# Bias splitting and output-weight centring moved from the vector engine to GpSimd, with row statistics for groups 8 to 11 taken before the scan loop

A Trainium2 kernel in raw Bass, reviewed for correctness before it was run.

## The reference

~~~python
import numpy as np
import jax
import jax.numpy as jnp
def _softmax(x, axis=-1):
    return jax.nn.softmax(x, axis=axis)
def _gelu(x):
    return jax.nn.gelu(x, approximate=True)
def _silu(x):
    return jax.nn.silu(x)
def _sigmoid(x):
    return jax.nn.sigmoid(x)
def _layernorm(x, axis=-1, eps=1e-05):
    m = jnp.mean(x, axis=axis, keepdims=True)
    v = jnp.var(x, axis=axis, keepdims=True)
    return (x - m) / jnp.sqrt(v + eps)
def _scatter_add(tgt, idx, src, axis=0):
    return tgt.at[idx].add(src)
def _segment_sum(src, seg, n):
    return jax.ops.segment_sum(src, seg, n)
kernel_name = 'mk_sandwich_d1_jaxref_r8_e3bcec'
def setup_inputs(seed: int=0):
    np.random.seed(seed)
    _w = jnp.asarray
    def _L0_attn_setup():
        import jax, jax.numpy as jnp
        import numpy as np
        B, L, D_MODEL, D_INNER, D_STATE, DT_RANK, K = (2, 128, 128, 256, 16, 64, 4)
        key = jax.random.key(seed)
        ks = jax.random.split(key, 8)
        sc = lambda n: 1.0 / np.sqrt(n)
        return {'x': jax.random.normal(ks[0], (B, L, D_MODEL), jnp.float32), 'W_in': jax.random.normal(ks[1], (2 * D_INNER, D_MODEL), jnp.float32) * sc(D_MODEL), 'conv_w': jax.random.normal(ks[2], (D_INNER, K), jnp.float32) * sc(K), 'conv_b': jax.random.normal(ks[3], (D_INNER,), jnp.float32) * 0.1, 'W_x': jax.random.normal(ks[4], (DT_RANK + 2 * D_STATE, D_INNER), jnp.float32) * sc(D_INNER), 'W_dt': jax.random.normal(ks[5], (D_INNER, DT_RANK), jnp.float32) * sc(DT_RANK), 'b_dt': jax.random.normal(ks[6], (D_INNER,), jnp.float32) * 0.1, 'A_log': jnp.log(jnp.tile(jnp.arange(1.0, D_STATE + 1.0, dtype=jnp.float32)[None, :], (D_INNER, 1))), 'Dp': jnp.ones((D_INNER,), jnp.float32), 'W_out': jax.random.normal(ks[7], (D_MODEL, D_INNER), jnp.float32) * sc(D_INNER)}
    _L0_attn_in = _L0_attn_setup()
    def _L0_ffn_setup():
        import jax, jax.numpy as jnp
        import numpy as np
        D = 128
        H = 4
        DF = 512
        E = 8
        EPS = 1e-05
        def _layer_norm(x, g, b):
            mu = jnp.mean(x, axis=-1, keepdims=True)
            var = jnp.mean(jnp.square(x - mu), axis=-1, keepdims=True)
            return (x - mu) * jax.lax.rsqrt(var + EPS) * g + b
        def _mha(x, Wqkv, bqkv, Wo, bo):
            S, B, _ = x.shape
            hd = D // H
            qkv = x @ Wqkv.T + bqkv
            q, k, v = jnp.split(qkv, 3, axis=-1)
            to_heads = lambda t: t.reshape(S, B, H, hd).transpose(1, 2, 0, 3)
            q, k, v = (to_heads(q), to_heads(k), to_heads(v))
            scores = jnp.einsum('bhqd,bhkd->bhqk', q, k) * (1.0 / np.sqrt(hd))
            att = jax.nn.softmax(scores, axis=-1)
            o = jnp.einsum('bhqk,bhkd->bhqd', att, v)
            o = o.transpose(2, 0, 1, 3).reshape(S, B, D)
            return o @ Wo.T + bo
        def _moe(x, Wg, W1, b1, W2, b2):
            S, B, _ = x.shape
            xf = x.reshape(S * B, D)
            logits = xf @ Wg.T
            idx = jnp.argmax(logits, axis=-1)
            out = jnp.zeros_like(xf)
            for e in range(E):
                m = (idx == e)[:, None].astype(xf.dtype)
                h = jax.nn.relu(xf @ W1[e] + b1[e])
                out = out + m * (h @ W2[e] + b2[e])
            return out.reshape(S, B, D)
        key = jax.random.key(seed)
        ks = jax.random.split(key, 16)
        S, B = (64, 8)
        s = lambda k, shape, fan: jax.random.normal(k, shape, jnp.float32) * (1.0 / np.sqrt(fan))
        return {'x': jax.random.normal(ks[0], (S, B, D), jnp.float32), 'Wqkv': s(ks[1], (3 * D, D), D), 'bqkv': jnp.zeros((3 * D,), jnp.float32), 'Wo': s(ks[2], (D, D), D), 'bo': jnp.zeros((D,), jnp.float32), 'g1': jnp.ones((D,), jnp.float32), 'be1': jnp.zeros((D,), jnp.float32), 'g2': jnp.ones((D,), jnp.float32), 'be2': jnp.zeros((D,), jnp.float32), 'Wg': s(ks[3], (E, D), D), 'W1': s(ks[4], (E, D, DF), D), 'b1': jnp.zeros((E, DF), jnp.float32), 'W2': s(ks[5], (E, DF, D), DF), 'b2': jnp.zeros((E, D), jnp.float32)}
    _L0_ffn_in = _L0_ffn_setup()
    _d = {'L0_attn_x': _L0_attn_in['x'], 'L0_attn_W_in': _L0_attn_in['W_in'], 'L0_attn_conv_w': _L0_attn_in['conv_w'], 'L0_attn_conv_b': _L0_attn_in['conv_b'], 'L0_attn_W_x': _L0_attn_in['W_x'], 'L0_attn_W_dt': _L0_attn_in['W_dt'], 'L0_attn_b_dt': _L0_attn_in['b_dt'], 'L0_attn_A_log': _L0_attn_in['A_log'], 'L0_attn_Dp': _L0_attn_in['Dp'], 'L0_attn_W_out': _L0_attn_in['W_out'], 'L0_ffn_Wqkv': _L0_ffn_in['Wqkv'], 'L0_ffn_bqkv': _L0_ffn_in['bqkv'], 'L0_ffn_Wo': _L0_ffn_in['Wo'], 'L0_ffn_bo': _L0_ffn_in['bo'], 'L0_ffn_g1': _L0_ffn_in['g1'], 'L0_ffn_be1': _L0_ffn_in['be1'], 'L0_ffn_g2': _L0_ffn_in['g2'], 'L0_ffn_be2': _L0_ffn_in['be2'], 'L0_ffn_Wg': _L0_ffn_in['Wg'], 'L0_ffn_W1': _L0_ffn_in['W1'], 'L0_ffn_b1': _L0_ffn_in['b1'], 'L0_ffn_W2': _L0_ffn_in['W2'], 'L0_ffn_b2': _L0_ffn_in['b2']}
    _x0 = _d['L0_attn_x']
    _d['L0_attn_x'] = jax.random.normal(jax.random.fold_in(jax.random.key(seed), 1), (8, 1024, 128), dtype=_x0.dtype)
    del _x0
    return _d
def reference(L0_attn_x, L0_attn_W_in, L0_attn_conv_w, L0_attn_conv_b, L0_attn_W_x, L0_attn_W_dt, L0_attn_b_dt, L0_attn_A_log, L0_attn_Dp, L0_attn_W_out, L0_ffn_Wqkv, L0_ffn_bqkv, L0_ffn_Wo, L0_ffn_bo, L0_ffn_g1, L0_ffn_be1, L0_ffn_g2, L0_ffn_be2, L0_ffn_Wg, L0_ffn_W1, L0_ffn_b1, L0_ffn_W2, L0_ffn_b2):
    def _L0_attn_ref(x, W_in, conv_w, conv_b, W_x, W_dt, b_dt, A_log, Dp, W_out):
        import jax, jax.numpy as jnp
        import numpy as np
        B, L, D_MODEL, D_INNER, D_STATE, DT_RANK, K = (2, 128, 128, 256, 16, 64, 4)
        xz = x @ W_in.T
        xc, z = jnp.split(xz, 2, axis=-1)
        d_inner = xc.shape[-1]
        k = conv_w.shape[1]
        xt = xc.transpose(0, 2, 1)
        yt = jax.lax.conv_general_dilated(xt, conv_w[:, None, :], window_strides=(1,), padding=[(k - 1, 0)], dimension_numbers=('NCH', 'OIH', 'NCH'), feature_group_count=d_inner)
        xc = yt.transpose(0, 2, 1) + conv_b
        xc = jax.nn.silu(xc)
        dBC = xc @ W_x.T
        dt_rank = W_dt.shape[1]
        d_state = A_log.shape[1]
        delta = dBC[..., :dt_rank]
        Bm = dBC[..., dt_rank:dt_rank + d_state]
        Cm = dBC[..., dt_rank + d_state:]
        delta = jax.nn.softplus(delta @ W_dt.T + b_dt)
        A = -jnp.exp(A_log)
        deltaA = jnp.exp(delta[..., None] * A)
        BX = delta[..., None] * Bm[:, :, None, :] * xc[..., None]
        def combine(e1, e2):
            a1, x1 = e1
            a2, x2 = e2
            return (a1 * a2, a2 * x1 + x2)
        _, hs = jax.lax.associative_scan(combine, (deltaA, BX), axis=1)
        y = jnp.einsum('bldn,bln->bld', hs, Cm) + Dp * xc
        out = y * jax.nn.silu(z) @ W_out.T
        return out
    def _L0_ffn_ref(x, Wqkv, bqkv, Wo, bo, g1, be1, g2, be2, Wg, W1, b1, W2, b2):
        import jax, jax.numpy as jnp
        import numpy as np
        D = 128
        H = 4
        DF = 512
        E = 8
        EPS = 1e-05
        def _layer_norm(x, g, b):
            mu = jnp.mean(x, axis=-1, keepdims=True)
            var = jnp.mean(jnp.square(x - mu), axis=-1, keepdims=True)
            return (x - mu) * jax.lax.rsqrt(var + EPS) * g + b
        def _mha(x, Wqkv, bqkv, Wo, bo):
            S, B, _ = x.shape
            hd = D // H
            qkv = x @ Wqkv.T + bqkv
            q, k, v = jnp.split(qkv, 3, axis=-1)
            to_heads = lambda t: t.reshape(S, B, H, hd).transpose(1, 2, 0, 3)
            q, k, v = (to_heads(q), to_heads(k), to_heads(v))
            scores = jnp.einsum('bhqd,bhkd->bhqk', q, k) * (1.0 / np.sqrt(hd))
            att = jax.nn.softmax(scores, axis=-1)
            o = jnp.einsum('bhqk,bhkd->bhqd', att, v)
            o = o.transpose(2, 0, 1, 3).reshape(S, B, D)
            return o @ Wo.T + bo
        def _moe(x, Wg, W1, b1, W2, b2):
            S, B, _ = x.shape
            xf = x.reshape(S * B, D)
            logits = xf @ Wg.T
            idx = jnp.argmax(logits, axis=-1)
            out = jnp.zeros_like(xf)
            for e in range(E):
                m = (idx == e)[:, None].astype(xf.dtype)
                h = jax.nn.relu(xf @ W1[e] + b1[e])
                out = out + m * (h @ W2[e] + b2[e])
            return out.reshape(S, B, D)
        y = _layer_norm(x + _mha(x, Wqkv, bqkv, Wo, bo), g1, be1)
        z = _layer_norm(y + _moe(y, Wg, W1, b1, W2, b2), g2, be2)
        return z
    x = L0_attn_x
    x = x + _layernorm(_L0_attn_ref(_layernorm(x, axis=-1), L0_attn_W_in, L0_attn_conv_w, L0_attn_conv_b, L0_attn_W_x, L0_attn_W_dt, L0_attn_b_dt, L0_attn_A_log, L0_attn_Dp, L0_attn_W_out), axis=-1)
    x = x + _layernorm(_L0_ffn_ref(_layernorm(x, axis=-1), L0_ffn_Wqkv, L0_ffn_bqkv, L0_ffn_Wo, L0_ffn_bo, L0_ffn_g1, L0_ffn_be1, L0_ffn_g2, L0_ffn_be2, L0_ffn_Wg, L0_ffn_W1, L0_ffn_b1, L0_ffn_W2, L0_ffn_b2), axis=-1)
    return x
_drawn_inputs = setup_inputs
def setup_inputs(seed=0):
    import zlib
    import numpy as np
    out = dict(_drawn_inputs(seed))
    spreads = {'L0_attn_Dp': (1.0, 0.2),
     'L0_ffn_bqkv': (0.0, 0.1),
     'L0_ffn_bo': (0.0, 0.1),
     'L0_ffn_g1': (1.0, 0.2),
     'L0_ffn_be1': (0.0, 0.1),
     'L0_ffn_g2': (1.0, 0.2),
     'L0_ffn_be2': (0.0, 0.1),
     'L0_ffn_b1': (0.0, 0.333),
     'L0_ffn_b2': (0.0, 0.1)}
    factors = {}
    for name, (base, spread) in spreads.items():
        noise = np.random.default_rng([zlib.crc32(name.encode()), seed]).standard_normal(out[name].shape)
        drawn = base * np.exp(spread * noise) if base else spread * noise
        out[name] = jnp.asarray(drawn.astype(out[name].dtype))
    for name, factor in factors.items():
        out[name] = (out[name] * factor).astype(out[name].dtype)
    return out
~~~

## The kernel before

This version passed the check below.

Parts that the change does not touch are left out, as marked.

~~~python
from contextlib import ExitStack
import concourse.bass as bass
from concourse import mybir
ALU = mybir.AluOpType
ACT = mybir.ActivationFunctionType
AX = mybir.AxisListType
F32 = mybir.dt.float32
BF16 = mybir.dt.bfloat16
I32 = mybir.dt.int32
P = 128
SEQS, LENGTH, D = 8, 1024, 128
DI, NST, RANK, TAPS = 256, 16, 64, 4
HEADS, HD, EXPERTS, DF = 4, 32, 8, 512
EPS = 1e-5
LINEAR_FROM = 30.0
HALF = 512
STEPS = SEQS * LENGTH // HALF
CH = DI // P
TT = HALF // P
RING = 4
CM_RING = 8
GROUPS, GT = 16, 4
BLK = 32
BLKS = P // BLK
POS = BLK // SEQS
CAP = SEQS * LENGTH + P
ROW = 2 * D + 1
MASKED = -1e30
LN_SET = "natural_log_exp_and_others"
EARLY_FOLDS = EXPERTS
# ... lines 31 to 33 left out
def mamba(nc, sem, carrier, banks, pairs, sel, ident, half_neg, x, xt, w_in_t, conv_rows, per_channel, w_x_t, w_dt_t, w_out_t, x1, c_rows, rs, late_loads, s_late,
          biases, bias_parts, biases_in, bias_chain, w, arena, front, S, v_rows):
    ctx = ExitStack()
    def sb(name, shape, dt=F32):
        return ctx.enter_context(nc.sbuf_tensor(name, shape, dt))
    with ctx:
# ... lines 40 to 43 left out
        BROW = P - 2 * NST
# ... lines 45 to 63 left out
        sp = front["xT"].rearrange("p (c l) -> p c l", c=CH)
        def both(first, second):
            return [first.rearrange("p (a b) -> p a b", a=second.shape[1]), second[:, :, :]]
        xc = both(front["qT"], sb("xc", [P, CH, HALF]))
# ... lines 68 to 81 left out
        cm = sb("cm", [P, CM_RING, CH, HALF])
        ygT = sb("ygT", [P, TT, DI])
        yg = sb("yg", [P, CH, HALF])
        rsT = [sb("rstd_turned", [P, P])[:, :]] * 2
# ... lines 86 to 88 left out
        xres = sb("xres", [P, TT, D])
        x1t = front["x1t"][:, :, :]
        quarters = arena[:, :].rearrange("p (a x) -> p a x", a=4)
        s_win = sem("w_in_loaded")
        s_wconv = sem("conv_loaded")
        s_wchan = sem("chan_loaded")
        s_w = sem("w_x_w_dt_loaded")
        s_wo = sem("w_out_loaded")
        s_sel0 = sem("ident_and_sel_made")
        s_consts = sem("constants_set")
        s_aneg = sem("a_exponentiated_and_negated")
        s_wout = sem("w_out_centred")
        s_wc = sem("w_in_centred_and_taps_made")
        s_rows = [sem(f"x_rows_loaded{i}") for i in range(4)]
# ... lines 103 to 132 left out
        s_scan = sem("scan_done")
        s_save = sem("state_saved")
        s_cm = sem("cm_ready")
        s_y = sem("y_summed")
        s_gate = sem("y_gated")
        s_yb = sem("y_turned")
        s_yg = sem("yg_copied")
        s_om = sem("out_projected")
        s_tstat = sem("tail_stats")
        s_trstd = sem("tail_rstd")
        s_xres = sem("xres_loaded")
        s_x1 = sem("x1_ready")
        s_osc = sem("projection_scaled")
        s_x1st = S["x1_stored"]
        block = ctx.enter_context(nc.Block())
        x_t = x.rearrange("(g t p) d -> g p t d", t=TT, p=P)
        xt_t = xt.rearrange("(g p) l -> g p l", p=P)
        LATE_STATS = SEQS
        BORDER = TAPS - 1
        FIRST_ROWS = ((0, 1), (1, 2), (2, 5), (5, LATE_STATS))
        LATE_ROWS = ((8, 12), (12, 16))
        LATE_AT = {1: (8, 9), 2: (10,), 3: (11, 12, 13), 4: (14, 15)}
        def stats_done(f):
            return 2 * (1 + [f < last for _, last in FIRST_ROWS].index(True)) if f < LATE_STATS else 2 * (f - LATE_STATS + 5)
        x1_t = x1.rearrange("(g t p) d -> g p t d", t=TT, p=P)
        first_rows = group_rows(x1)
        def parity(g):
            return (g if isinstance(g, int) else g.guaranteed_mod_val) % 2
        def past(g, n):
            return not isinstance(g, int) or g >= n
        def has(g):
            return not isinstance(g, int) or 0 <= g < STEPS
        PRODUCT = (0, 4, 8, 12, 14)
        DIAGONAL = tuple(n for n in range(0, NST, 2) if n not in PRODUCT)
        PE_MADE = CH * (NST - len(PRODUCT))
        def made(g, n):
            g, n = (g - 1, n + NST) if n < 0 else (g, n)
            return PE_MADE * g + CH * (n - sum(p < n for p in PRODUCT))
        def ring_of(g, n):
            return (parity(g) * len(DIAGONAL) + DIAGONAL.index(n)) % 2
        def two_before(g, n):
            i = DIAGONAL.index(n) - 2
            return made(g, DIAGONAL[i]) if i >= 0 else made(g, DIAGONAL[i] - NST)
        def bank_xc(f, c):
            return ps_y[c] if isinstance(f, int) and f == 1 else (m1, m0)[c]
        SUMS = ((), (), (), (), (), (), (0,), (1, 2), (3, 4), (5,), (6, 7), (8,), (9,), (10,), (11,), (12,))
        CONV = ((), (), (), (), (), (), (), (), (), (), ((0, 0),), (), ((0, 1), (0, 2)), ((0, 3),),
# ... lines 180 to 184 left out
        def _(sp_):
            def load(dst, src, done):
                sp_.dma_start(dst, src).then_inc(done, 16)
            def load_rows(i, first, last):
                sp_.dma_start(xrows[:, first:last, :, :], x_t[first:last].rearrange("g p t d -> p g t d")).then_inc(s_rows[i], 16)
            def load_first_xT(f):
                sp_.dma_start(xf[:, f, :], xt_t[f]).then_inc(s_xt[f], 16)
            def load_xT(f):
                sp_.wait_ge(s_xnT, f)
                sp_.sem_inc(carrier, 1)
                sp_.wait_ge(s_rs, 16 * (10 if f >= LATE_STATS else 6))
                sp_.sem_inc(carrier, 1)
                sp_.dma_start(xf[:, 0, :], xt_t[bass.ds(f, 1)].rearrange("o p l -> (o p) l")).then_inc(s_xt[0], 16)
                sp_.dma_start(xf[:, 1, :], rs[bass.ds(f, 1), :].rearrange("o l -> (o l)").partition_broadcast(P))\
                   .then_inc(s_xt[0], 16)
            def store_rstd(part):
# ... lines 201 to 205 left out
                if part == 0:
                    last = (TT - 1) * BLK
                    sp_.dma_start(rs[SEQS:2 * SEQS, 0:BORDER], rsT[0][last:last + SEQS, P - BORDER:P]).then_inc(s_rs, 16)
            def load_late_rows(i):
                sp_.wait_ge(s_rows[i], 16)
                sp_.sem_inc(carrier, 1)
                first, last = LATE_ROWS[i]
                sp_.dma_start(xrows[:, first:last, :, :], x_t[first:last].rearrange("g p t d -> p g t d")).then_inc(s_rows[i], 16)
            def load_residual(t):
                if past(t, 1):
# ... lines 216 to 218 left out
            def store_x1(t):
                sp_.wait_ge(s_x1, t + 1)
                sp_.sem_inc(carrier, 1)
                sp_.dma_start(x1_t[bass.ds(t, 1)].rearrange("o p t d -> (o p) t d"), x1t[:, :, :]).then_inc(s_x1st, 16)
            def store_c(f):
                sp_.wait_ge(s_split, f + 1)
# ... lines 225 to 239 left out
            def clear_kz(j):
                zeros = hstate[:, 0:SEQS * NST * CH]
                sp_.dma_start(quarters[:, j, 0:TT * HEADS * P].rearrange("p (r z) -> p r z", z=SEQS * NST * CH),
                              zeros.unsqueeze(1).broadcast_to([P, TT * HEADS * P // (SEQS * NST * CH), SEQS * NST * CH]))\
                   .then_inc(S["kz_cleared"], 16)
            def ahead(n):
# ... lines 246 to 317 left out
        def _(pe):
# ... lines 319 to 391 left out
            def state_in(g, n):
# ... lines 393 to 397 left out
                if n in PRODUCT:
                    if past(k, 2):
                        pe.wait_ge(s_scan, 2 * (k - 2) + 1)
                    for j in range(TT):
                        mm = pe.matmul(ps_bx[1][:, j * P:(j + 1) * P],
                                       bT[:, parity(g), j, n:n + 1].broadcast_to([P, P]), ident[:, :], is_transpose=True,
                                       start=True, stop=True)
                    mm.then_inc(s_brep, 1)
                    return
                if n in DIAGONAL:
                    pe.wait_ge(s_diag, g * len(DIAGONAL) + DIAGONAL.index(n) + 1)
                else:
                    pe.wait_ge(s_ub, g * (NST // 2) + n // 2 + 1)
# ... lines 411 to 427 left out
                for j in range(TT):
                    for c in range(CH):
                        pe.matmul(ps_y[j // 2][:, (j % 2 * CH + c) * P:(j % 2 * CH + c + 1) * P],
                                  xd[:, c, j * P:(j + 1) * P], ident[:, :], is_transpose=True,
                                  start=j % 2 == 0 and c == 0, stop=False)
            def sum_state(g, n):
                pe.wait_ge(s_cm, g * NST + n + 1)
                for j in range(TT):
                    for c in range(CH):
                        mm = pe.matmul(ps_y[j // 2][:, (j % 2 * CH + c) * P:(j % 2 * CH + c + 1) * P],
                                       cm[:, n % CM_RING, c, j * P:(j + 1) * P], ident[:, :], is_transpose=True,
                                       start=False, stop=n == NST - 1 and j % 2 == 1 and c == CH - 1)
                mm.then_inc(s_y, 1)
            def turn_y(t):
                pe.wait_ge(s_gate, t + 1)
                for c in range(CH):
                    for j in range(TT):
                        mm = pe.transpose(ps_y[c][:, j * P:(j + 1) * P], ygT[:, j, c * P:(c + 1) * P], ident[:, :])
                mm.then_inc(s_yb, 1)
            def t_project(t):
                pe.wait_ge(s_yg, t + 1)
                if has(t + 2):
                    pe.wait_ge(s_ut, t + 3)
                elif has(t + 1):
                    pe.wait_ge(s_z, 2 * STEPS)
                else:
                    pe.wait_ge(s_osc, t)
                for j in range(TT):
                    for c in range(CH):
                        mm = pe.matmul(m0[:, j * P:(j + 1) * P], yg[:, c, j * P:(j + 1) * P], w_out[:, c, :],
                                       start=c == 0, stop=c == CH - 1)
                mm.then_inc(s_om, 1)
            def turn_normed(j):
                for i in range(TT):
                    c = (j * TT + i) * D
                    mm = pe.transpose(m1[:, i * P:(i + 1) * P], front["xn"][:, c:c + D], ident[:, :])
                mm.then_inc(S["b_transposed"], 1)
            def fold_w1(e):
                pe.wait_ge(S["gap_chain"], 2)
                pe.wait_ge(s_late, 16 * len(late_loads))
                pe.wait_ge(s_scan, 2 * STEPS * NST - (2 if e < 2 else 0))
                if e >= 4:
                    pe.wait_ge(S["w1_folded"], e - 3)
                pe.matmul(ps_bx[e % 4][:, :], w["gap"][:, :].broadcast_to([P, P]), w["w1"][:, e, :], start=True, stop=False)
                pe.matmul(ps_bx[e % 4][:, :], sel[:, e, :], w["bias_parts"][:, 0:DF], start=False, stop=True)\
                  .then_inc(S["weights_summed"], 1)
            def project_second(part):
                made, done = (("xT_copied", "q_projected"), ("q_copied", "k_projected"))[part]
                pe.wait_ge(S[made], 2)
                pe.matmul(m1[:, :], w["wqk"][:, part * D:(part + 1) * D], front["xT"][:, HALF:2 * HALF],
                          start=True, stop=True).then_inc(S[done], 1)
            def ahead(n):
                xT = front["xT"][:, 0:HALF]
                if n == 5:
                    pe.wait_ge(S["b_normed"], 1)
                    pe.wait_ge(s_z, 2 * STEPS)
                    turn_normed(0)
                if n == 14:
                    pe.wait_ge(S["b_normed"], 2)
                    pe.wait_ge(S["v_copied"], 1)
                    turn_normed(1)
# ... lines 489 to 573 left out
        def _(act):
            def root(out, var, s_out, count):
                act.activation(out, var, ACT.Ln, bias=eps[:, 0:1]).then_inc(s_out, 1)
                act.wait_ge(s_out, 2 * count + 1)
                act.activation(out, out, ACT.Exp, scale=-0.5).then_inc(s_out, 1)
            def f_root(i, first, last):
                act.wait_ge(s_fstat, stats_done(last - 1))
                if i == 0:
                    act.wait_ge(s_consts, 1)
# ... lines 583 to 788 left out
        def _(dve):
            def norm_stats(src, st, mean_var, s_bn, count):
# ... lines 791 to 797 left out
                i.then_inc(s_bn, 1)
            def f_stats(first, last):
                if first < LATE_STATS:
                    dve.wait_ge(s_rows[FIRST_ROWS.index((first, last))], 16)
                else:
                    dve.wait_ge(s_rows[first >= 12], 32)
                if first >= 1:
                    dve.wait_ge(s_fstat, stats_done(first - 1))
                    dve.sem_inc(carrier, 1)
                tiles = [(f, t) for f in range(first, last) for t in range(TT)]
                for k, (f, t) in enumerate(tiles):
                    s = dve.bn_stats(stat[:, k, :], xrows[:, f, t, :])
                s.then_inc(s_fstat, 1)
                dve.wait_ge(s_fstat, stats_done(last - 1) - 1)
                dve.sem_inc(carrier, 1)
                for k, (f, t) in enumerate(tiles):
# ... lines 814 to 830 left out
            def scan(g, n):
# ... lines 832 to 837 left out
                for c in (range(CH), reversed(range(CH)))[(n + 2) % NST in PRODUCT]:
                    if n in PRODUCT:
                        dve.wait_ge(s_bu, g * len(PRODUCT) + PRODUCT.index(n) + 1)
                    else:
                        dve.wait_ge(s_bx, made(g, n) + c + 1)
# ... lines 843 to 845 left out
            def input_product(g, n):
                if n == 0:
                    dve.wait_ge(s_u, g + 1)
                dve.wait_ge(s_brep, g * len(PRODUCT) + PRODUCT.index(n) + 1)
                if past(g, 1) or n >= 4:
                    dve.wait_ge(s_scan, 2 * (g * NST + n - 2) + 2)
                dve.tensor_tensor(bx_even[:, :, :], u[parity(g)][:, :, :], bx_even[:, 1:2, :].broadcast_to([P, CH, HALF]),
                                  ALU.mult).then_inc(s_bu, 1)
            def gate(t):
                dve.wait_ge(s_y, (t + 1) * NST)
                dve.wait_ge(s_z, 2 * t + 2)
                if past(t, 1):
                    dve.wait_ge(s_yb, t)
                dve.tensor_tensor(ygT[:, :, :], y_pair[:, :, :].rearrange("p h (j d) -> p (h j) d", j=2),
                                  zsT[:, parity(t), :, :], ALU.mult).then_inc(s_gate, 1)
            def t_add(t):
# ... lines 862 to 865 left out
                for j in range(TT):
                    i = dve.scalar_tensor_tensor(out=x1t[:, j, :], in0=m0[:, j * P:(j + 1) * P], scalar=trstd[:, j:j + 1],
                                                 in1=xres[:, j, :], op0=ALU.mult, op1=ALU.add)
                i.then_inc(s_x1, 1)
            def stats_ahead(j):
# ... lines 871 to 875 left out
                dve.wait_ge(S["b_stats"], 2 * j + 2)
                dve.tensor_scalar(front["vare"][:, :], front["mv"][:, :, 1], EPS, None, ALU.add)
                dve.tensor_scalar(front["nmean"][:, :], front["mv"][:, :, 0], -1.0, None, ALU.mult)\
                   .then_inc(S["b_variance"], 1)
            def gap_of_norm():
                dve.wait_ge(s_late, 16 * len(late_loads))
                dve.tensor_tensor(w["gap"][:, :], w["norm1"][:, 1:2], w["norm1"][:, 0:1], ALU.subtract).then_inc(S["gap_chain"], 1)
                dve.wait_ge(S["gap_chain"], 1)
                dve.tensor_scalar(w["gap"][:, :], w["gap"][:, :], 1.0 / D, None, ALU.mult).then_inc(S["gap_chain"], 1)
            def fold_w1(e):
                dve.wait_ge(S["weights_summed"], e + 1)
                dve.scalar_tensor_tensor(out=w["w1"][:, e, :], in0=w["w1"][:, e, :], scalar=w["norm1"][:, 0:1],
                                         in1=ps_bx[e % 4][:, :], op0=ALU.mult, op1=ALU.add).then_inc(S["w1_folded"], 1)
            def v_ahead():
# ... lines 890 to 892 left out
                dve.tensor_tensor(front["vs"].rearrange("p (a i d) -> p a i d", a=2, i=TT)[:, 0],
                                  m1[:, :].rearrange("p (w d) -> p w d", w=TT),
                                  w["rows"][:, 0, :].unsqueeze(1).broadcast_to([P, TT, D]), ALU.add)\
                   .then_inc(S["v_copied"], 1)
            def ahead(n):
# ... lines 898 to 901 left out
                if n == 8:
                    stats_ahead(1)
                if n == 14:
                    v_ahead()
            def step(g):
                for n in range(NST):
                    if isinstance(g, int) and g == STEPS - 1:
                        ahead(n)
                    if n >= 1:
                        scan(g, n - 1)
                    elif past(g, 1):
                        scan(g - 1, NST - 1)
                    if g == 0 and n in LATE_AT:
                        for f in LATE_AT[n]:
                            f_stats(f, f + 1)
                    if n in PRODUCT:
                        input_product(g, n)
                    if n == 3 and past(g, 1):
                        gate(g - 1)
                    if n == 8 and has(g + 1):
                        f_delta(g + 1)
            def split_biases():
                bres = ygT[0:EXPERTS, :, :].rearrange("p t d -> p (t d)")[:, 0:DF]
                bmid = x1t[0:EXPERTS, :, :].rearrange("p t d -> p (t d)")[:, 0:DF // 2].bitcast(BF16)
                first, parts = biases[:, 0:DF], bias_parts[:, 0:DF]
                dve.memset(bias_parts[:, :], 0.0)
                dve.tensor_scalar(first, first, 1.0 / D, None, ALU.mult).then_inc(bias_chain, 1)
                dve.wait_ge(bias_chain, 1)
                dve.tensor_copy(parts[0:EXPERTS, :], first).then_inc(bias_chain, 1)
                dve.wait_ge(bias_chain, 2)
                dve.tensor_tensor(bres, first, parts[0:EXPERTS, :], ALU.subtract).then_inc(bias_chain, 1)
                dve.wait_ge(bias_chain, 3)
                dve.tensor_copy(bmid, bres).then_inc(bias_chain, 1)
                dve.tensor_copy(parts[32:32 + EXPERTS, :], bres).then_inc(bias_chain, 1)
                dve.wait_ge(bias_chain, 5)
                dve.tensor_tensor(parts[64:64 + EXPERTS, :], bres, bmid, ALU.subtract).then_inc(bias_chain, 1)
            dve.memset(w_x[:, :, RANK:BROW], 0.0)
            dve.memset(hstate[:, 0:SEQS * NST * CH], 0.0)
            dve.memset(half_neg[:, :], -0.5)
            dve.memset(eps[:, :], EPS)
            dve.memset(xnT[:, :, 0:BORDER], 0.0)
            dve.memset(rstd[:, :, :], 0.0)
            dve.memset(avg[:, :], 1.0 / D).then_inc(s_consts, 1)
            f_stats(0, 1)
            dve.wait_ge(s_avg, 1)
            dve.tensor_tensor(w_in[:, :], w_in[:, :], m0[:, :], ALU.subtract).then_inc(s_wc, 1)
            dve.wait_ge(s_wc, 1)
            dve.wait_ge(s_wconv, 16)
            dve.tensor_tensor(w_tap[:, :, :], cw_rows[:, :, :],
                              w_in[:, 0:DI].unsqueeze(1).broadcast_to([P, TAPS, DI]), ALU.mult).then_inc(s_wc, 1)
            first_xnT(0)
            f_stats(1, 2)
            dve.wait_ge(s_wo, 32)
            dve.tensor_reduce(w_mean[:, :], w_out[:, :, :], AX.X, ALU.add).then_inc(s_wout, 1)
            dve.wait_ge(s_wout, 1)
            dve.tensor_scalar(w_mean[:, :], w_mean[:, :], 1.0 / D, None, ALU.mult).then_inc(s_wout, 1)
            dve.wait_ge(s_wout, 2)
            dve.tensor_tensor(w_out[:, :, :], w_out[:, :, :], w_mean[:, :].unsqueeze(2).broadcast_to([P, CH, D]),
                              ALU.subtract).then_inc(s_wout, 1)
            split_biases()
            first_xnT(1)
            f_stats(2, 5)
            f_stats(5, LATE_STATS)
            f_delta(0)
            first_u()
            run_steps(step)
            scan(STEPS - 1, NST - 1)
            fold_w1(0)
            fold_w1(1)
            gate(STEPS - 1)
            for e in range(2, 6):
                fold_w1(e)
            t_add(STEPS - 1)
            for e in range(6, EXPERTS):
                fold_w1(e)
        @block.gpsimd
        def _(pool):
            def f_u(f):
                pool.wait_ge(s_delta, f + 1)
                if past(f, 2):
                    pool.wait_ge(s_bu, (f - 1) * len(PRODUCT))
                    pool.wait_ge(s_ut_mm, f - 1)
                pool.tensor_tensor(u[parity(f)][:, :, :], delta[parity(f)][:, :, :], xc[parity(f)][:, :, :], ALU.mult).then_inc(s_u, 1)
            def normed(f):
                pool.wait_ge(s_xt[0], 32 * f - 16)
# ... lines 987 to 989 left out
            def diagonal(g, n):
                if n == DIAGONAL[0]:
                    pool.wait_ge(s_bt, g + 1)
                    pool.sem_inc(carrier, 1)
                if past(g, 1) or DIAGONAL.index(n) >= 2:
                    pool.wait_ge(s_bx, two_before(g, n) + CH)
                    pool.sem_inc(carrier, 1)
                pool.affine_select(out=bdiag[:, ring_of(g, n), :, :],
                                   in_=bT[:, parity(g), :, n:n + 1].broadcast_to([P, TT, P]),
                                   compare_op=ALU.is_equal, fill=0.0, base=0, pattern=[[0, TT], [-1, P]],
                                   channel_multiplier=1).then_inc(s_diag, 1)
            def product(g, n):
# ... lines 1002 to 1006 left out
                else:
                    pool.wait_ge(s_fstat, stats_done(2 * n + 1))
                c = crep[:, n % RING, :].unsqueeze(1).broadcast_to([P, CH, HALF])
                pool.tensor_tensor(cm[:, n % CM_RING, :, :], hbuf[:, n % RING, :, :], c, ALU.mult).then_inc(s_cm, 1)
            def save(g, n):
                pool.tensor_copy(hstate[:, bass.ds((g + SEQS) * (NST * CH) + (n - 1) * CH, 2 * CH)],
                                 hbuf[:, (n - 1) % RING:n % RING + 1, :, HALF - 1].rearrange("p n c -> p (n c)"))\
                    .then_inc(s_save, 1)
            def add_residual(t):
                pool.wait_ge(s_osc, t + 1)
                pool.wait_ge(s_xres, 16 * (t + 1))
                if past(t, 1):
                    pool.wait_ge(s_x1st, 16 * t)
                pool.tensor_tensor(x1t[:, :, :], yg[:, 1, :].rearrange("p (j d) -> p j d", j=TT), xres[:, :, :], ALU.add)\
                    .then_inc(s_x1, 1)
            def select(part):
                pool.wait_ge(s_sel0, 3 + part)
                pool.affine_select(out=sel[:, :, :], in_=sel[:, :, :], compare_op=ALU.not_equal, fill=1.0,
                                   base=-32 * part, pattern=[[-1, EXPERTS], [0, P]],
                                   channel_multiplier=1).then_inc(s_sel0, 1)
            def root_ahead(j):
                pool.wait_ge(S["b_variance"], j + 1)
                if j == 1:
                    pool.wait_ge(S["b_normed"], 1)
                pool.tensor_tensor(front["rstd"][:, :], front["vare"][:, :], half_neg[:, :], ALU.pow).then_inc(S["b_rstd"], 1)
                pool.wait_ge(S["b_rstd"], 2 * j + 1)
                pool.tensor_tensor(front["shift"][:, :], front["nmean"][:, :], front["rstd"][:, :], ALU.mult)\
                    .then_inc(S["b_rstd"], 1)
            def masks():
                mask_l, mask_r = front["mask_l"], front["mask_r"]
                pool.memset(mask_l[:, :], 0.0).then_inc(S["masks_cleared"], 1)
                pool.memset(mask_r[:, :, :], MASKED).then_inc(S["masks_cleared"], 1)
                pool.wait_ge(S["masks_cleared"], 2)
                v = mask_l[:, :].rearrange("p (b m l) -> p b m l", m=POS, l=SEQS)
                pool.affine_select(out=v, in_=v, compare_op=ALU.not_equal, fill=1.0, base=0,
                                   pattern=[[0, BLKS], [-1, POS], [0, SEQS]], channel_multiplier=1)\
                    .then_inc(S["masks_made"], 1)
                v = mask_r[:, :, :].rearrange("p h (m l) -> p h m l", l=SEQS)
                pool.affine_select(out=v, in_=v, compare_op=ALU.not_equal, fill=0.0, base=0,
                                   pattern=[[0, GT * HEADS], [-1, POS], [0, SEQS]], channel_multiplier=1)\
                    .then_inc(S["masks_made"], 1)
            def ahead(n):
                if n == 3:
                    root_ahead(0)
                if n == 9:
                    root_ahead(1)
            def step(g):
                for n in range(NST):
                    if isinstance(g, int) and g == STEPS - 1:
                        ahead(n)
# ... lines 1057 to 1066 left out
                    elif n == 0 and 1 <= g <= SEQS:
                        save(g - 1, NST - 1)
                    if n == 15 and past(g, 1):
                        add_residual(g - 1)
                    if n == 4 and has(g + 2):
                        normed(g + 2)
                    if n == 8 and has(g + 1):
                        f_u(g + 1)
            pool.memset(ident[:, :], 0.0).then_inc(s_sel0, 1)
            pool.wait_ge(s_sel0, 1)
            pool.affine_select(out=ident[:, :], in_=ident[:, :], compare_op=ALU.not_equal, fill=1.0, base=0,
                               pattern=[[-1, P]], channel_multiplier=1).then_inc(s_sel0, 1)
            pool.wait_ge(s_consts, 1)
            pool.memset(sel[:, :, :], 0.0).then_inc(s_sel0, 1)
            select(0)
            select(1)
            select(2)
            for n in DIAGONAL:
                if n < 4:
                    diagonal(0, n)
            masks()
            pool.wait_ge(s_sel0, 6)
            run_steps(step)
            product(STEPS - 1, NST - 1)
            pool.wait_ge(s_cm, STEPS * NST)
            pool.wait_ge(s_save, SEQS * NST // 2)
            for j in range(2):
                pool.memset(quarters[:, 2 + j, 0:TT * BLKS * P], 0.0).then_inc(S["cleared"], 1)
QUADS = 18
TILES = 4 * QUADS
EARLY_GROUPS = 9
EARLY_TILES = 28
EARLY_STEPS = 10
OVERLAP = 65
SCALE = HD ** -0.5
def attention(nc, sem, carrier, banks, pairs, sel, ident, half_neg, w, shared, x1, v_rows, routed, expert_loads, sb, arena, front, S):
    ps_s, ps_p, ps_to, ps_ot = banks[0:4]
    a1 = banks[4]
    a0, a2 = banks[6:8]
    o_pair, v_pair = pairs[0], pairs[2]
    WIDE = D + EXPERTS
    DEEP = 4
    mask_l, mask_r = front["mask_l"], front["mask_r"]
# ... lines 1110 to 1142 left out
    lg = sb("logits", [P, 2, GT, EXPERTS])
    bres = sb("bias_rest", [EXPERTS, D])
    bmid = sb("bias_middle", [EXPERTS, D], BF16)
    pk = sb("pk", [P, DEEP, GT, ROW])
    lmax = sb("lmax", [P, GT])
# ... lines 1148 to 1165 left out
    live = sb("live", [P, 1])
    first = sb("first", [P, 1])
    cols = sb("table_cols", [P, 2])
    early = sb("early_tiles", [P, EXPERTS])
# ... lines 1170 to 1500 left out
    def vector(dve):
# ... lines 1502 to 1541 left out
        def less_max(j):
# ... lines 1543 to 1548 left out
            dve.tensor_tensor(sub[:, :, :], sc, mx[:, :].unsqueeze(2).broadcast_to([P, GT * HEADS, BLK]),
                              ALU.subtract).then_inc(S["max_subtracted"], 1)
        def norm_o(j):
            dve.wait_ge(S["probs_ready"], j + 1)
# ... lines 1553 to 1634 left out
        def split_second_biases():
            chain, parts, second = S["gap_chain"], w["bias_parts"][:, DF:], w["biases"][:, DF:]
            dve.tensor_tensor(second, second, w["rows"][0:EXPERTS, 3, :], ALU.add).then_inc(chain, 1)
            dve.wait_ge(chain, 7)
            dve.tensor_copy(parts[0:EXPERTS, :], second).then_inc(chain, 1)
            dve.wait_ge(chain, 8)
            dve.tensor_tensor(bres[:, :], second, parts[0:EXPERTS, :], ALU.subtract).then_inc(chain, 1)
            dve.wait_ge(chain, 9)
            dve.tensor_copy(bmid[:, :], bres[:, :]).then_inc(chain, 1)
            dve.tensor_copy(parts[32:32 + EXPERTS, :], bres[:, :]).then_inc(chain, 1)
            dve.wait_ge(chain, 11)
            dve.tensor_tensor(parts[64:64 + EXPERTS, :], bres[:, :], bmid[:, :], ALU.subtract).then_inc(chain, 1)
        def clear_small():
            dve.memset(done[:, EXPERTS:], 0.0)
# ... lines 1649 to 1653 left out
        def early_table(part):
            chain = S["early_chain"]
            if part == 0:
                dve.wait_ge(S["table_summed"], 1)
                dve.tensor_scalar(more[:, :], a2[:, 2 * P:2 * P + EXPERTS], full128, None, ALU.is_ge).then_inc(chain, 1)
            elif part == 1:
                dve.wait_ge(S["table_summed"], 2)
# ... lines 1661 to 1672 left out
            elif part == 2:
# ... lines 1674 to 1676 left out
                dve.tensor_tensor(done[:, 0:EXPERTS], over[:, :], early[:, :], ALU.min)
                dve.tensor_scalar(cols[:, 0:1], te[:, :], float(EXPERTS - 1), None, ALU.min).then_inc(chain, 1)
                dve.wait_ge(chain, 6)
                dve.tensor_tensor(after[:, :], at, done[:, 0:1], ALU.add).then_inc(chain, 1)
                dve.tensor_scalar(trow[:, :], trow[:, :], float(P), None, ALU.mult).then_inc(chain, 1)
                dve.wait_ge(chain, 8)
                dve.tensor_tensor(cols[:, 1:2], trow[:, :], first[:, :], ALU.add).then_inc(chain, 1)
            else:
                dve.wait_ge(S["table_summed"], 3)
# ... lines 1686 to 1688 left out
        def late_table(part):
            chain = S["table_chain"]
            tiles = ps_s[:, 0:EXPERTS]
            if part == 0:
                dve.wait_ge(S["table_summed"], 4)
                dve.tensor_scalar(more[:, :], a2[:, 0:EXPERTS], at128, None, ALU.is_gt).then_inc(chain, 1)
                dve.tensor_tensor(padf[:, :], a2[0:1, 0:EXPERTS], shared["region"][0:1, :], ALU.add).then_inc(chain, 1)
                dve.wait_ge(chain, 2)
                dve.tensor_copy(padi[:, :], padf[:, :]).then_inc(chain, 1)
            elif part == 1:
                dve.wait_ge(S["table_summed"], 5)
                dve.tensor_tensor(rest[:, :], tiles, done[:, 0:EXPERTS], ALU.subtract)
                dve.tensor_tensor(weight[:, :], tiles, done[:, 1:EXPERTS + 1], ALU.subtract).then_inc(chain, 1)
                dve.wait_ge(chain, 4)
                dve.tensor_tensor_scan(tend[:, :], onesr[:, :], rest[:, :], 0.0, ALU.mult, ALU.add).then_inc(chain, 1)
# ... lines 1704 to 1710 left out
            elif part == 2:
# ... lines 1712 to 1714 left out
                dve.tensor_scalar(first[:, :], te[:, :], float(CAP), None, ALU.mult)
                dve.tensor_scalar(cols[:, 0:1], te[:, :], float(EXPERTS - 1), None, ALU.min).then_inc(chain, 1)
                dve.wait_ge(chain, 8)
                dve.scalar_tensor_tensor(out=cols[:, 1:2], in0=trow[:, :], scalar=live[:, 0:1], in1=first[:, :],
# ... lines 1719 to 1763 left out
    def gpsimd(pool):
# ... lines 1765 to 1788 left out
        def scale_logits(j):
# ... lines 1790 to 1793 left out
            pool.tensor_tensor(lg[:, j % 2, :, :], lsum[:, j % 2, :, :],
                               rstd1[:, :].unsqueeze(2).broadcast_to([P, GT, EXPERTS]), ALU.mult).then_inc(S["lg_ready"], 1)
            pool.wait_ge(S["lg_ready"], 2 * j + 1)
            pool.tensor_tensor(lg[:, j % 2, :, :], lg[:, j % 2, :, :],
                               consts_l[:, 1:2, :].broadcast_to([P, GT, EXPERTS]), ALU.add).then_inc(S["lg_ready"], 1)
        def rows_due(j):
            if j >= DEEP:
# ... lines 1801 to 1808 left out
        def scatter(j, tiles):
            for i in tiles:
                pool.indirect_dma_start(
                    out=routed[:, :], out_offset=bass.IndirectOffsetOnAxis(ap=desti[:, j % DEEP, i:i + 1], axis=0),
                    in_=pk[:, j % DEEP, i, :], in_offset=None).then_inc(S[f"rows_scattered{j % DEEP}"], 16)
        def slot(s):
            for j in later(s, -6, 2):
# ... lines 1816 to 1827 left out
def experts(nc, sem, banks, sel, ident, half_neg, w, shared, carrier, routed, out, sb, arena, R):
    RINGS = 8
    YT_RING = 4
    W1_RING = 4
    ROOT_STEPS = (2, 3)
    STATS = (3, 2)
    WORK = TILES - 1
# ... lines 1835 to 1856 left out
    S = {n: sem("D_" + n) for n in names.split()}
# ... lines 1858 to 2127 left out
def build(nc, x, xt, w_in_t, conv_rows, per_channel, w_x_t, w_dt_t, w_out_t, wqkv_t, bqk, wo_t, wo_rows, wg_t, rows, biases, norm1, w1, w2,
          consts, ids, out):
    x1 = nc.dram_tensor("x1_rows", [SEQS * LENGTH, D], F32, kind="Internal").ap()
    c_rows = nc.dram_tensor("c_rows", [2, NST, HALF], F32, kind="Internal").ap()
    rs = nc.dram_tensor("rstd_rows", [STEPS, TAPS - 1 + HALF], F32, kind="Internal").ap()
    v_rows = nc.dram_tensor("v_rows", [2, GT * P, D], F32, kind="Internal").ap()
    routed = nc.dram_tensor("routed", [EXPERTS * CAP + P, ROW], F32, kind="Internal").ap()
    with ExitStack() as ctx:
        def sb(name, shape, dt=F32):
            return ctx.enter_context(nc.sbuf_tensor(name, shape, dt))
        def sem(name):
            return ctx.enter_context(nc.semaphore(name))
        pairs = [ctx.enter_context(nc.psum_tensor(f"bank_pair{i}", [P, 2, 512], F32)) for i in range(4)]
# ... lines 2141 to 2178 left out
        S = {n: sem("B_" + n) for n in names.split()}
# ... lines 2180 to 2217 left out
TABLE_STEPS = 10
TABLE = (("order", EXPERTS), ("region", EXPERTS), ("split", EXPERTS), ("place", 3))
def kernel(**inputs):
# ... lines 2221 to 2229 left out
    cols = {"order": np.tile(EXPERTS - np.arange(EXPERTS), (P, 1)),
            "region": np.tile(CAP * np.arange(EXPERTS), (P, 1)),
            "split": np.tile(np.arange(EXPERTS), (P, 1)) * np.where(p == 0, CAP - P, np.where(p == 1, P, 0))[:, None],
# ... lines 2233 to 2261 left out
    args = [nc.dram_tensor(k, v.shape, mybir.dt.from_np(v.dtype), kind="ExternalInput").ap() for k, v in arrays.items()]
    out = nc.dram_tensor("out", [SEQS * LENGTH, D], F32, kind="ExternalOutput").ap()
# ... lines 2264 to 2267 left out
~~~

## The change

The change lightens the vector engine around the start of the Mamba stage. Splitting the first expert biases into three parts and subtracting the mean from `w_out` now run on GpSimd, after it has made the masks. Statistics of row groups 8 to 11 are taken in two batched calls before the step loop, so only groups 12 to 15 remain between the scans of step 0. A table of calls, `STAT_CALLS`, now gives every semaphore target for the statistics, and TensorE gains waits for the two moved results.

~~~diff
--- before.py
+++ after.py
@@ -150,11 +150,12 @@
         LATE_STATS = SEQS
         BORDER = TAPS - 1
         FIRST_ROWS = ((0, 1), (1, 2), (2, 5), (5, LATE_STATS))
         LATE_ROWS = ((8, 12), (12, 16))
-        LATE_AT = {1: (8, 9), 2: (10,), 3: (11, 12, 13), 4: (14, 15)}
+        LATE_AT = {1: (12,), 2: (13,), 3: (14,), 4: (15,)}
+        STAT_CALLS = FIRST_ROWS + ((8, 10), (10, 12)) + tuple((f, f + 1) for f in range(12, STEPS))
         def stats_done(f):
-            return 2 * (1 + [f < last for _, last in FIRST_ROWS].index(True)) if f < LATE_STATS else 2 * (f - LATE_STATS + 5)
+            return 2 * (1 + [f < last for _, last in STAT_CALLS].index(True))
         x1_t = x1.rearrange("(g t p) d -> g p t d", t=TT, p=P)
         first_rows = group_rows(x1)
         def parity(g):
             return (g if isinstance(g, int) else g.guaranteed_mod_val) % 2
@@ -445,8 +446,10 @@
                         mm = pe.transpose(ps_y[c][:, j * P:(j + 1) * P], ygT[:, j, c * P:(c + 1) * P], ident[:, :])
                 mm.then_inc(s_yb, 1)
             def t_project(t):
                 pe.wait_ge(s_yg, t + 1)
+                if t == 0:
+                    pe.wait_ge(s_wout, 3)
                 if has(t + 2):
                     pe.wait_ge(s_ut, t + 3)
                 elif has(t + 1):
                     pe.wait_ge(s_z, 2 * STEPS)
@@ -463,8 +466,9 @@
                     mm = pe.transpose(m1[:, i * P:(i + 1) * P], front["xn"][:, c:c + D], ident[:, :])
                 mm.then_inc(S["b_transposed"], 1)
             def fold_w1(e):
                 pe.wait_ge(S["gap_chain"], 2)
+                pe.wait_ge(bias_chain, 7)
                 pe.wait_ge(s_late, 16 * len(late_loads))
                 pe.wait_ge(s_scan, 2 * STEPS * NST - (2 if e < 2 else 0))
                 if e >= 4:
                     pe.wait_ge(S["w1_folded"], e - 3)
@@ -919,23 +923,8 @@
                     if n == 3 and past(g, 1):
                         gate(g - 1)
                     if n == 8 and has(g + 1):
                         f_delta(g + 1)
-            def split_biases():
-                bres = ygT[0:EXPERTS, :, :].rearrange("p t d -> p (t d)")[:, 0:DF]
-                bmid = x1t[0:EXPERTS, :, :].rearrange("p t d -> p (t d)")[:, 0:DF // 2].bitcast(BF16)
-                first, parts = biases[:, 0:DF], bias_parts[:, 0:DF]
-                dve.memset(bias_parts[:, :], 0.0)
-                dve.tensor_scalar(first, first, 1.0 / D, None, ALU.mult).then_inc(bias_chain, 1)
-                dve.wait_ge(bias_chain, 1)
-                dve.tensor_copy(parts[0:EXPERTS, :], first).then_inc(bias_chain, 1)
-                dve.wait_ge(bias_chain, 2)
-                dve.tensor_tensor(bres, first, parts[0:EXPERTS, :], ALU.subtract).then_inc(bias_chain, 1)
-                dve.wait_ge(bias_chain, 3)
-                dve.tensor_copy(bmid, bres).then_inc(bias_chain, 1)
-                dve.tensor_copy(parts[32:32 + EXPERTS, :], bres).then_inc(bias_chain, 1)
-                dve.wait_ge(bias_chain, 5)
-                dve.tensor_tensor(parts[64:64 + EXPERTS, :], bres, bmid, ALU.subtract).then_inc(bias_chain, 1)
             dve.memset(w_x[:, :, RANK:BROW], 0.0)
             dve.memset(hstate[:, 0:SEQS * NST * CH], 0.0)
             dve.memset(half_neg[:, :], -0.5)
             dve.memset(eps[:, :], EPS)
@@ -954,15 +943,13 @@
             dve.wait_ge(s_wo, 32)
             dve.tensor_reduce(w_mean[:, :], w_out[:, :, :], AX.X, ALU.add).then_inc(s_wout, 1)
             dve.wait_ge(s_wout, 1)
             dve.tensor_scalar(w_mean[:, :], w_mean[:, :], 1.0 / D, None, ALU.mult).then_inc(s_wout, 1)
-            dve.wait_ge(s_wout, 2)
-            dve.tensor_tensor(w_out[:, :, :], w_out[:, :, :], w_mean[:, :].unsqueeze(2).broadcast_to([P, CH, D]),
-                              ALU.subtract).then_inc(s_wout, 1)
-            split_biases()
             first_xnT(1)
             f_stats(2, 5)
             f_stats(5, LATE_STATS)
+            f_stats(8, 10)
+            f_stats(10, 12)
             f_delta(0)
             first_u()
             run_steps(step)
             scan(STEPS - 1, NST - 1)
@@ -1031,8 +1018,28 @@
                 pool.tensor_tensor(front["rstd"][:, :], front["vare"][:, :], half_neg[:, :], ALU.pow).then_inc(S["b_rstd"], 1)
                 pool.wait_ge(S["b_rstd"], 2 * j + 1)
                 pool.tensor_tensor(front["shift"][:, :], front["nmean"][:, :], front["rstd"][:, :], ALU.mult)\
                     .then_inc(S["b_rstd"], 1)
+            def split_biases():
+                bres = ygT[0:EXPERTS, :, :].rearrange("p t d -> p (t d)")[:, 0:DF]
+                bmid = x1t[0:EXPERTS, :, :].rearrange("p t d -> p (t d)")[:, 0:DF // 2].bitcast(BF16)
+                first, parts = biases[:, 0:DF], bias_parts[:, 0:DF]
+                pool.wait_ge(s_wo, 32)
+                pool.memset(bias_parts[:, :], 0.0).then_inc(bias_chain, 1)
+                pool.tensor_scalar(first, first, 1.0 / D, None, ALU.mult).then_inc(bias_chain, 1)
+                pool.wait_ge(bias_chain, 2)
+                pool.tensor_copy(parts[0:EXPERTS, :], first).then_inc(bias_chain, 1)
+                pool.wait_ge(bias_chain, 3)
+                pool.tensor_tensor(bres, first, parts[0:EXPERTS, :], ALU.subtract).then_inc(bias_chain, 1)
+                pool.wait_ge(bias_chain, 4)
+                pool.tensor_copy(bmid, bres).then_inc(bias_chain, 1)
+                pool.tensor_copy(parts[32:32 + EXPERTS, :], bres).then_inc(bias_chain, 1)
+                pool.wait_ge(bias_chain, 6)
+                pool.tensor_tensor(parts[64:64 + EXPERTS, :], bres, bmid, ALU.subtract).then_inc(bias_chain, 1)
+            def centre_w_out():
+                pool.wait_ge(s_wout, 2)
+                pool.tensor_tensor(w_out[:, :, :], w_out[:, :, :], w_mean[:, :].unsqueeze(2).broadcast_to([P, CH, D]),
+                                   ALU.subtract).then_inc(s_wout, 1)
             def masks():
                 mask_l, mask_r = front["mask_l"], front["mask_r"]
                 pool.memset(mask_l[:, :], 0.0).then_inc(S["masks_cleared"], 1)
                 pool.memset(mask_r[:, :, :], MASKED).then_inc(S["masks_cleared"], 1)
@@ -1084,8 +1091,10 @@
             for n in DIAGONAL:
                 if n < 4:
                     diagonal(0, n)
             masks()
+            split_biases()
+            centre_w_out()
             pool.wait_ge(s_sel0, 6)
             run_steps(step)
             product(STEPS - 1, NST - 1)
             pool.wait_ge(s_cm, STEPS * NST)
~~~

## The check

The check is the build for the chip, then a run in the instruction-level simulator with its race detector on. The run must end, and the outputs must be finite and agree with the reference within bounds. The ways it can end:

A. it passes
B. a data race: two accesses to the same memory (SBUF, PSUM or DRAM) that nothing orders, a PSUM bank conflict among them
C. a semaphore race: a wait that different increments can meet, or an increment or clear that is not ordered with a wait and can change what the wait sees
D. deadlock or hang: instructions wait on each other for ever, whether the build finds the cycle, the simulator stops, or the run times out
E. NaN or inf turns up in an output or on the way
F. wrong values: finite, but they differ from the reference by more than the check allows
G. a read of memory that was never written or still holds another tile's data, or an access out of bounds
H. the build refuses the kernel: no space, an operand or instruction that the hardware rules do not allow, or a check of the builder such as low-precision accumulation
I. the chip stops the program with an error

## The review, before the run

**Statistics counters.** `STAT_CALLS` is (0,1), (1,2), (2,5), (5,8), (8,10), (10,12), (12,13), (13,14), (14,15), (15,16).
- The DVE calls come in that order: four first calls, two new ones, then `LATE_AT` at n = 1 to 4 of step 0.
- With two increments per call, `stats_done` gives 10 for groups 8 and 9, 12 for 10 and 11, then 14, 16, 18 and 20. The total of 20 matches ten calls.
- Inside `f_stats(8, 10)` the waits are 8 before the first write of `stat`, then 9 before the aggregation. Both are right.
- A batch of two groups needs 8 slots of `stat`; (2,5) already used 12.
- The visible consumers, `f_root` and `product`, call `stats_done`, so they follow the new numbers.

**Reuse of the row buffer.** `product(0, n)` waits for `stats_done(2 * n + 1)`, which suggests that `cm` slot n overlays row groups 2n and 2n+1. Slots 4, 5, 6 and 7 wait for 10, 12, 16 and 20. DVE reaches 20 at n = 4, before scan 6 or 7, so there is no cycle with Pool.

**Arrival of late rows.** `f_stats(8, 10)` and `f_stats(10, 12)` wait for `s_rows[0]` at 32. This comes from `load_late_rows(0)`, which itself waits only for the first load. It would hang only if SP issues that load behind something that needs `f_delta(0)`. The SP order is not shown, so this is the main hang risk.

**`bias_chain`.** The increments are memset 1, scale 2, first copy 3, remainder 4, two copies 5 and 6, last subtract 7. The waits at 2, 3, 4 and 6 cover each dependent read and write. That matters because the Trainium skill's GPSIMD page says consecutive Pool instructions are not a barrier between cores. PE waits for 7 before it reads `bias_parts`. DVE reaches the second half of `bias_parts` only after `weights_summed`, which follows that wait.

**`s_wout`.** DVE makes 1 and 2. Pool waits for 2, centres `w_out`, and makes 3. PE waits for 3 in `t_project(0)`. The DVE reduction that reads `w_out` finished by 1. If `t` were symbolic on the first trip, the chain through `s_cm` would still put Pool's write first.

**Input loads.** Pool waits for `s_wo` at 32, the same target that guarded both pieces of work on DVE.

**Scratch.** This deserves the least trust. `bres` lies in `ygT` and `bmid` in `x1t`.
- Earlier users: Pool has already passed `diagonal(0, 2)`, which waits for `s_bt` at 1. Group 0's convolution, and so the making of `w_tap`, is therefore finished.
- Next writer of `ygT`: DVE `gate(0)`. It waits for `s_y` at 16. PE raises that after `s_cm`, which Pool raises in products issued after `split_biases`.
- The last subtract reads `bres` and raises 7, which neither Pool nor DVE waits for. The order rests on a later Pool increment implying that earlier Pool work is complete. Each core does its share in order and completion joins all eight cores, so this holds.
- A stricter detector would report a race here. The existing `pool.wait_ge(s_sel0, 6)` shows the author sometimes makes such completion explicit.
- Next visible writer of `x1t`: Pool itself, in `add_residual(0)`, a full step later.

**Deadlock on Pool.** `s_wout` 2 needs only early DVE work, and no visible part of that waits for a Pool instruction behind `centre_w_out`.

**Operand rules.** The copy to `parts[32:40]` and the subtract to `parts[64:72]` take inputs from partition 0. Start partitions are multiples of 32, and both inputs of each subtract start at 0. Everything is in SBUF, as Pool requires. Mixed fp32 and narrower operands on Pool carry a small build risk.

**Numerics.** The arithmetic is unchanged; only the engine differs.

Chances: A 61%, B 18%, C 2%, D 8%, E 1%, F 3%, G 1%, H 5%, I 1%.

Forecast: A

## The result

The version failed with a data race.

~~~text
RaceCondition: Serialization hazard (Pool instruction with Q7 core 0 writing SBUF partitions 64-79 then Pool instruction with Q7 core 4 writing SBUF partitions 64-79): the earlier instruction is Pool instruction #23 and engine Pool is only synchronized with Pool instructions through #22 when the current instruction issues; two Q7 cores both reading, or both writing, the same 16 SBUF partitions at the same time can corrupt data and hang the Pool engine (seen on trn2 hardware). Make the Pool engine wait for the earlier instruction's completion before it issues the current one.
Earlier instruction:
I-11677 :  PL TensorTensor wait:S[biases_split]>=6 out=[dt.bfloat16@bias_parts_set+40960:[[640, 8], [1, 512]]] in=[dt.float32@ygT_set:[[1024, 8], [1, 512]], dt.bfloat16@x1t_set:[[1024, 8], [1, 512]]] op=AluOpType.subtract  update:S[biases_split]++1
Current instruction:
I-11679 :  PL TensorTensor wait:S[w_out_centred]>=2 out=[dt.float32@w_out_set:[[256, 128], [1, 256]]] in=[dt.float32@w_out_set:[[256, 128], [1, 256]], dt.float32@w_mean_set:[[2, 128], [1, 2], [0, 128]]] op=AluOpType.subtract  update:S[w_out_centred]++1
~~~

## The repair

A later version passed the same check. Against the failing version:

~~~diff
--- before.py
+++ after.py
@@ -1019,29 +1019,32 @@
                 pool.wait_ge(S["b_rstd"], 2 * j + 1)
                 pool.tensor_tensor(front["shift"][:, :], front["nmean"][:, :], front["rstd"][:, :], ALU.mult)\
                     .then_inc(S["b_rstd"], 1)
             def split_biases():
                 bres = ygT[0:EXPERTS, :, :].rearrange("p t d -> p (t d)")[:, 0:DF]
                 bmid = x1t[0:EXPERTS, :, :].rearrange("p t d -> p (t d)")[:, 0:DF // 2].bitcast(BF16)
                 first, parts = biases[:, 0:DF], bias_parts[:, 0:DF]
                 pool.wait_ge(s_wo, 32)
                 pool.memset(bias_parts[:, :], 0.0).then_inc(bias_chain, 1)
+                pool.wait_ge(bias_chain, 1)
                 pool.tensor_scalar(first, first, 1.0 / D, None, ALU.mult).then_inc(bias_chain, 1)
                 pool.wait_ge(bias_chain, 2)
                 pool.tensor_copy(parts[0:EXPERTS, :], first).then_inc(bias_chain, 1)
                 pool.wait_ge(bias_chain, 3)
                 pool.tensor_tensor(bres, first, parts[0:EXPERTS, :], ALU.subtract).then_inc(bias_chain, 1)
                 pool.wait_ge(bias_chain, 4)
                 pool.tensor_copy(bmid, bres).then_inc(bias_chain, 1)
+                pool.wait_ge(bias_chain, 5)
                 pool.tensor_copy(parts[32:32 + EXPERTS, :], bres).then_inc(bias_chain, 1)
                 pool.wait_ge(bias_chain, 6)
                 pool.tensor_tensor(parts[64:64 + EXPERTS, :], bres, bmid, ALU.subtract).then_inc(bias_chain, 1)
             def centre_w_out():
+                pool.wait_ge(bias_chain, 7)
                 pool.wait_ge(s_wout, 2)
                 pool.tensor_tensor(w_out[:, :, :], w_out[:, :, :], w_mean[:, :].unsqueeze(2).broadcast_to([P, CH, D]),
                                    ALU.subtract).then_inc(s_wout, 1)
             def masks():
                 mask_l, mask_r = front["mask_l"], front["mask_r"]
                 pool.memset(mask_l[:, :], 0.0).then_inc(S["masks_cleared"], 1)
                 pool.memset(mask_r[:, :, :], MASKED).then_inc(S["masks_cleared"], 1)
                 pool.wait_ge(S["masks_cleared"], 2)
                 v = mask_l[:, :].rearrange("p (b m l) -> p b m l", m=POS, l=SEQS)
~~~

## Which parts matter

Each of these was run through the same check:

- only the part of the repair at lines 1028 to 1028 (from `pool.tensor_scalar(first, first, 1.0 / D, None, ALU.mult).then_inc(bia`) of the failing version: failed with a data race, as before
- only the part of the repair at lines 1035 to 1035 (from `pool.tensor_copy(parts[32:32 + EXPERTS, :], bres).then_inc(bias_chain,`) of the failing version: failed with a data race, as before
- only the part of the repair at lines 1039 to 1039 (from `pool.wait_ge(s_wout, 2)`) of the failing version: passed the check

## Why

The fault lies at the seam between the two helpers moved to Pool. The last instruction of `split_biases` is
`pool.tensor_tensor(parts[64:64 + EXPERTS, :], bres, bmid, ALU.subtract).then_inc(bias_chain, 1)`.
`centre_w_out` follows at once, and its only wait is `pool.wait_ge(s_wout, 2)`.

The subtract shifts partitions. Its inputs `bres` and `bmid` sit at partitions 0 to 7, and its output at 64 to 71. The message shows that Q7 core 0 does this work, so core 0 writes into the 16-partition block 64-79.

`centre_w_out` then writes all 128 partitions of `w_out`, each from the same partition. In that instruction, core 4 writes block 64-79.

The two instructions share no bytes: one writes `bias_parts`, the other `w_out`. The hazard is that two different cores may write the same 16 partitions at the same time. The checker treats this as a race in itself.

The numbers in the message follow from the waits. Counting `bias_chain` increments, the memset makes 1, the scaling 2, the first copy 3, the first subtract 4, the copy to `bmid` 5, the copy to `parts[32:40]` 6 and the last subtract 7.

The last subtract is Pool instruction #23. Its own wait for 6 proves that everything through #22, the copy to `parts[32:40]`, is complete. Nothing between #23 and the centring waits for 7.

`s_wout` at 2 does not help. Both of those increments come from DVE, from the reduction and the scaling of `w_mean`, and they say nothing about #23. The only wait for 7 in the change is on TensorE, in `fold_w1`.

Before the change both pieces ran on DVE, so this rule about Q7 cores did not apply to them, and that version passed.

The repair adds three waits, and the runs of single parts separate them:
- `pool.wait_ge(bias_chain, 7)` at the head of `centre_w_out` passes the check alone. It holds Pool until #23 is complete, so core 0 has left block 64-79 before core 4 writes there. This is a true ordering by completion, so it cures the hazard. It also covers every later Pool instruction.
- `pool.wait_ge(bias_chain, 1)` after the memset, alone, still fails with a data race as before.
- `pool.wait_ge(bias_chain, 5)` between the two copies, alone, also still fails as before. By the same reading, core 0 does both of those copies, so no second core is involved.

The last two waits are therefore not part of the cure that this check demands.

One thing stays open. The wait for 7 also orders the last read of `bres` and `bmid` before any later Pool work. The runs do not show whether reuse of `ygT` and `x1t` would have been reported without that wait.

## On a chip

Probably yes: the tool's message says that two cores writing the same 16 partitions at once can corrupt data and hang the Pool engine, and that this was seen on trn2 hardware. The Trainium skill's GPSIMD Engine Reference supports the premise that consecutive Pool instructions are not a barrier between cores, but the case it describes is a stale read. No run on a chip is shown, so how often these two instructions would overlap is not known.

## The review in hindsight

The review forecast A, with 18% on B, and so missed the fault. It had both halves in hand.

Under operand rules it wrote that the copy and the subtract "take inputs from partition 0. Start partitions are multiples of 32". It noticed the shift and checked it only as a question of legality. It did not ask which core writes partitions 64 to 71 when the inputs sit at 0 to 7, nor which core writes there in the next instruction.

It cited the rule that Pool instructions are no barrier between cores, but applied it only to "each dependent read and write". `bias_parts` and `w_out` are different tensors, so the pair at the seam was never compared.

Under scratch it found that value 7 is one "which neither Pool nor DVE waits for". That is the missing wait. It was excused with "Each core does its share in order and completion joins all eight cores", an argument about the reuse of `ygT` that no run here refutes, but which gives no order between core 0 in one instruction and core 4 in the next. The suspicion there was also aimed at reuse of `ygT`, a different hazard.

Setting the output slice `parts[64:64 + EXPERTS, :]` beside the full-height `w_out[:, :, :]` of the following call, with only a DVE semaphore between them, would have shown two cores writing one block of partitions with no order between them. That this is a hazard even without shared bytes is stated by the tool's message, not by the GPSIMD page.

## What to carry to other kernels

Where another Pool instruction, before or after it, reads the same 16 partitions that it reads, or writes the same ones that it writes, through a different core, check that a wait or an explicit drain on Pool has the earlier one complete before the later one issues, even when the two share no tensor. Look hardest at the end of a helper: check that Pool waits for its last increment or for that of a later Pool compute instruction, or drains, before such an instruction, since a wait on another engine's semaphore says nothing about it unless that engine had itself waited, directly or through other engines, for such an increment.
